# A change to a kernel

A Trainium2 kernel in raw Bass for eight cores. Each change is traced through the code before it is run; then its result is given, and at the end why.

## The inputs

From the reference program:

~~~python
kernel_name = 'mk_seq_preln_d1_jaxref_2048_846929'
def setup_inputs(seed: int = 0):
    np.random.seed(seed)
    _w = jnp.asarray
    def _L0_attn_setup():
        import jax, jax.numpy as jnp
        import numpy as np
        B, T, D, S = (4, 4096, 2048, 2048)
        EPS = 1e-05
        def _rmsnorm(x, w, eps):
            var = jnp.mean(jnp.square(x), axis=-1, keepdims=True)
            return x * jax.lax.rsqrt(var + eps) * w
        def _linear_scan(f, z):
            def step(h, fz):
                f_t, z_t = fz
                h = f_t * h + z_t
                return (h, h)
            h0 = jnp.zeros((f.shape[0], f.shape[2]), dtype=f.dtype)
            fT = jnp.swapaxes(f, 0, 1)
            zT = jnp.swapaxes(z, 0, 1)
            _, hs = jax.lax.scan(step, h0, (fT, zT))
            return jnp.swapaxes(hs, 0, 1)
        key = jax.random.key(seed)
        ks = jax.random.split(key, 10)
        sd = 1.0 / np.sqrt(D)
        ss = 1.0 / np.sqrt(S)
        return {'x': jax.random.normal(ks[0], (B, T, D), dtype=jnp.float32), 'rms_w': jnp.ones((D,), dtype=jnp.float32), 'Wf_w': jax.random.uniform(ks[1], (S, D), minval=-sd, maxval=sd, dtype=jnp.float32), 'Wf_b': jax.random.uniform(ks[2], (S,), minval=-sd, maxval=sd, dtype=jnp.float32), 'Wzg_w': jax.random.uniform(ks[3], (S, D), minval=-sd, maxval=sd, dtype=jnp.float32), 'Wz_w': jax.random.uniform(ks[4], (S, D), minval=-sd, maxval=sd, dtype=jnp.float32), 'Wga_w': jax.random.uniform(ks[5], (S, D), minval=-sd, maxval=sd, dtype=jnp.float32), 'Wgb_w': jax.random.uniform(ks[6], (S, D), minval=-sd, maxval=sd, dtype=jnp.float32), 'Wout_w': jax.random.uniform(ks[7], (D, S), minval=-ss, maxval=ss, dtype=jnp.float32), 'Wout_b': jax.random.uniform(ks[8], (D,), minval=-ss, maxval=ss, dtype=jnp.float32)}
    _L0_attn_in = _L0_attn_setup()
    def _L0_ffn_setup():
        import jax, jax.numpy as jnp
        import numpy as np
        TOPK = 2
        key = jax.random.key(seed)
        ks = jax.random.split(key, 6)
        B, T, H, S, r, ad = (2, 4096, 2048, 32, 16, 32)
        h = jax.random.normal(ks[0], (B, T, H), dtype=jnp.float32)
        Wr = jax.random.normal(ks[1], (S, H), dtype=jnp.float32) * 0.02
        U = jax.random.normal(ks[2], (S, H, r), dtype=jnp.float32) * 0.02
        V = jax.random.normal(ks[3], (S, r, H), dtype=jnp.float32) * 0.02
        attr = jax.random.normal(ks[4], (S, ad), dtype=jnp.float32) * 0.02
        Wa = jax.random.normal(ks[5], (1, ad), dtype=jnp.float32) * 0.02
        return {'h': h, 'Wr': Wr, 'U': U, 'V': V, 'attr': attr, 'Wa': Wa}
    _L0_ffn_in = _L0_ffn_setup()
    _d = {
        "L0_attn_x": _L0_attn_in["x"],
        "L0_attn_rms_w": _L0_attn_in["rms_w"],
        "L0_attn_Wf_w": _L0_attn_in["Wf_w"],
        "L0_attn_Wf_b": _L0_attn_in["Wf_b"],
        "L0_attn_Wzg_w": _L0_attn_in["Wzg_w"],
        "L0_attn_Wz_w": _L0_attn_in["Wz_w"],
        "L0_attn_Wga_w": _L0_attn_in["Wga_w"],
        "L0_attn_Wgb_w": _L0_attn_in["Wgb_w"],
        "L0_attn_Wout_w": _L0_attn_in["Wout_w"],
        "L0_attn_Wout_b": _L0_attn_in["Wout_b"],
        "L0_ffn_Wr": _L0_ffn_in["Wr"],
        "L0_ffn_U": _L0_ffn_in["U"],
        "L0_ffn_V": _L0_ffn_in["V"],
        "L0_ffn_attr": _L0_ffn_in["attr"],
        "L0_ffn_Wa": _L0_ffn_in["Wa"],
    }
    _x0 = _d["L0_attn_x"]
    _d["L0_attn_x"] = jax.random.normal(jax.random.fold_in(jax.random.key(seed), 1), (8, 2048, 2048), dtype=_x0.dtype)
    del _x0
    return _d
~~~

## The kernel

This version passes the check below. Parts that the changes do not touch are left out, as marked.

~~~python
import numpy as np
from contextlib import ExitStack
import concourse.bass as bass
import concourse.mybir as mybir
from concourse.bass_utils import run_bass_kernel_spmd
F32 = mybir.dt.float32
BF16 = mybir.dt.bfloat16
AF = mybir.ActivationFunctionType
ALU = mybir.AluOpType
AX = mybir.AxisListType
EPS = 1e-5
D = T = S = 2048
NE, R, AD = 32, 16, 32
KD = 16
NC = 16
NJ = 8
H = 512
GA, GB, ZG, Z, F = range(5)
A11, S3, A12, A22, S1, S2, S4 = range(7)
B11, T4, B21, B22, T1, T2, T3 = range(7)
BANK_A, BANK_D, BANK_B, BANK_C = range(4)
PRODUCTS = (("P1", A11, B11, BANK_A), ("P6", S2, T2, BANK_D), ("P7", S3, T3, BANK_B),
            ("P5", S1, T1, BANK_C), ("P2", A12, B21, BANK_A), ("P4", A22, T4, BANK_B),
            ("P3", S4, B22, BANK_C))
BANK_OF = {"11": BANK_A, "22": BANK_D, "21": BANK_B, "12": BANK_C}
STEPS = [(p, b, sc) for p, b in ((GA, 0), (GB, 0), (GA, 1), (GB, 1), (ZG, 0), (ZG, 1), (Z, 0), (Z, 1), (F, 0), (F, 1))
         for sc in range(2)]
NS = len(STEPS)
GROUPS = [(0, p, 1) for p in range(5)]
GROUPS += [(j, p, i) for j in range(1, NJ)
           for p, i in ((GA, 0), (GA, 1), (GB, 0), (GB, 1), (ZG, 0), (ZG, 1), (Z, 0), (F, 0), (Z, 1), (F, 1))]
NG = len(GROUPS)
WHEN = {key: g for g, key in enumerate(GROUPS)}
SET_OF = [5 + g if j == 0 else 5 * j + 5 + p for g, (j, p, i) in enumerate(GROUPS)]
NSET = SET_OF[-1] + 1
FIRST = {m: SET_OF.index(m) for m in range(5, NSET)}
LAST = {m: NG - 1 - SET_OF[::-1].index(m) for m in range(5, NSET)}
SUMS_IN = {FIRST[m] - (1 if m <= 10 or m % 5 == F else 2): m for m in range(6, NSET)}
def v_bank(c, n):
    return n if c >= NC - 3 else (4, 5, 6, 4)[n]
def step_bank(h):
    return 2 * ((h // 2) % 2) + h % 2
def base_of(g):
    return 4 * ((g + 1) % 2)
def quarter(step):
    return str(step[1] + 1) + str(step[2] + 1)
def tr_bank(c):
    return 4 + 2 * (c % 2)
def dve_blocks(c):
    return 8 * (c % 2)
class Signal:
    def __init__(self, sem, known, step=1):
        self.sem, self.known, self.step = sem, known, step
        self.n = 0
        self.table = {}
    def mark(self, *key):
        self.n += self.step
        self.table[key] = self.n
        return self.step
    def at(self, *key):
        return self.known[key] if self.known else self.step
def build_program():
    return emit_program(emit_program({})[1])[0]
def emit_program(tables):
    nc = bass.Bass("TRN2", target_bir_lowering=False)
    x_h = nc.dram_tensor("x", [T, D], F32, kind="ExternalInput")
    wp_h = nc.dram_tensor("wp", [5 * NJ * 128, 4096], F32, kind="ExternalInput")
    wo_h = nc.dram_tensor("wo", [4 * 128, KD * 512], F32, kind="ExternalInput")
    u_h = nc.dram_tensor("u", [128, KD * 512], F32, kind="ExternalInput")
    v_h = nc.dram_tensor("v", [128, 4 * D], F32, kind="ExternalInput")
    wr_h = nc.dram_tensor("wr", [128, KD * NE], F32, kind="ExternalInput")
    rmsfb_h = nc.dram_tensor("rmsfb", [128, 2 * KD], F32, kind="ExternalInput")
    woutb_h = nc.dram_tensor("woutb", [1, D], F32, kind="ExternalInput")
    attwa_h = nc.dram_tensor("attwa", [AD, NE + 128], F32, kind="ExternalInput")
    id_h = nc.dram_tensor("idm", [128, 128], F32, kind="ExternalInput")
    out_h = nc.dram_tensor("out", [T, D], F32, kind="ExternalOutput")
    wob_h = nc.dram_tensor("wob", [4 * 128, KD * 512], BF16, kind="Internal")
    ub_h = nc.dram_tensor("ub", [128, KD * 512], BF16, kind="Internal")
    vb_h = nc.dram_tensor("vb", [128, 4 * D], BF16, kind="Internal")
    gs_h = nc.dram_tensor("gs", [8 * 128, 14 * 256], BF16, kind="Internal")
    es = ExitStack()
    E = es.enter_context
    aop = E(nc.sbuf_tensor("aop", [128, 2 * 7 * 8 * H], BF16))
    wset = E(nc.sbuf_tensor("wset", [128, 3 * 7 * 1024], BF16))
    cu = E(nc.sbuf_tensor("cu", [128, 6 * H], F32))
    sg = E(nc.sbuf_tensor("sg", [128, 2 * 2 * 1024], BF16))
    og = E(nc.sbuf_tensor("og", [128, 2 * 2 * 1024], BF16))
    zb = E(nc.sbuf_tensor("zb", [128, 2 * 2 * 1024], BF16))
    fh = E(nc.sbuf_tensor("fh", [128, 4 * 1024], BF16))
    idbf = E(nc.sbuf_tensor("idbf", [128, 128], BF16))
    rmsfb = E(nc.sbuf_tensor("rmsfb_s", [128, 2 * KD], F32))
    wr_sb = E(nc.sbuf_tensor("wr_sb", [128, KD * NE], BF16))
    attwa = E(nc.sbuf_tensor("attwa_s", [AD, NE + 128], F32))
    bout3 = E(nc.sbuf_tensor("bout3", [128, 512], F32))
    awb = E(nc.sbuf_tensor("awb", [128, NE], F32))
    s0 = E(nc.sbuf_tensor("s0", [128, 2], BF16))
    stats = E(nc.sbuf_tensor("stats", [128, 2 * 24], F32))
    lnp = E(nc.sbuf_tensor("lnp", [128, NC * 12], F32))
    l2 = E(nc.sbuf_tensor("l2", [128, 2 * 8], F32))
    rt = E(nc.sbuf_tensor("rt", [128, 2 * 16], F32))
    top8 = E(nc.sbuf_tensor("top8", [128, 2 * 8], F32))
    zap = E(nc.sbuf_tensor("zap", [128, 2 * NE], F32))
    msk = E(nc.sbuf_tensor("msk", [128, 2 * NE], F32))
    pexp = E(nc.sbuf_tensor("pexp", [128, 2 * NE], F32))
    g0 = E(nc.sbuf_tensor("g0", [128, 2 * NE], F32))
    junk = E(nc.sbuf_tensor("junk", [128, 2 * NE], F32))
    ps = [E(nc.psum_tensor(f"ps{i}", [128, 512], F32)) for i in range(8)]
    rmsw, wfb = rmsfb[:, 0:KD], rmsfb[:, KD:2 * KD]
    def a_op(i, op):
        return aop[:, (i * 7 + op) * 8 * H:(i * 7 + op + 1) * 8 * H]
    def w_op(m, op):
        return wset[:, ((m % 3) * 7 + op) * 1024:((m % 3) * 7 + op + 1) * 1024]
    def c_u(g, k):
        return cu[:, ((g % 2) * 3 + k) * H:((g % 2) * 3 + k + 1) * H]
    def block_of(buf, i, q):
        off = (i * 2 + int(q[1]) - 1) * 1024 + (int(q[0]) - 1) * H
        return buf[:, off:off + H]
    def state_of(buf, i, b):
        return buf[:, (i * 2 + b) * 1024:(i * 2 + b + 1) * 1024]
    def fb_of(q):
        off = (int(q[1]) - 1) * 1024 + (int(q[0]) - 1) * H
        return fh[:, off:off + H]
# ... lines 123 to 127 left out
    u_sb = aop1[:, 8192:16384]
    v_sb = aop1[:, 16384:24576]
    h2t = [aop0[:, 24576:26624], aop0[:, 26624:28672]]
    x1 = [aop1[:, 24576:28672].bitcast(F32), cu[:, 0:2048], wset[:, 17408:21504].bitcast(F32),
          zb[:].bitcast(F32)]
    bout = [wset[:, 3584 + n * 1024:4608 + n * 1024].bitcast(F32) for n in range(3)] + [bout3[:]]
    gin = [wset[:, 0:3584], wset[:, 13312:16896]]
    h2 = [sg[:, 0:2048], wset[:, 11264:13312]]
    gu = [sg[:, 2048:2560], sg[:, 2560:3072]]
    xin2 = [wset[:, 7168:11264].bitcast(F32), fh[:].bitcast(F32)]
    gut = [cu[:, 2048:2304].bitcast(BF16), cu[:, 2304:2560].bitcast(BF16)]
    psb = [p[:].bitcast(BF16) for p in ps]
    sc_ps = ps[7][:, 0:NE]
    gut_ps = psb[7][:, 512:1024]
    signals = {}
    def signal(name, step=1):
        signals[name] = Signal(E(nc.semaphore(name)), tables.get(name, {}), step)
        return signals[name]
    rms_ld = signal("rms_ld", 16)
    att_ld = signal("att_ld", 16)
    idbf_ld = signal("idbf_ld", 16)
    wr_ld = signal("wr_ld", 16)
    x_ld = [signal(f"x_ld{b}", 16) for b in range(6)]
    w_ld = [signal(f"w_ld{s}", 16) for s in range(3)]
    cast_st = signal("cast_st", 16)
    g_st = [signal(f"g_st{b}", 16) for b in range(4)]
    wo_ld = [signal(f"wo_ld{n}", 16) for n in range(4)]
    uv_ld = [signal(f"uv_ld{n}", 16) for n in range(2)]
    b_ld = signal("b_ld", 16)
    g_ld = [signal(f"g_ld{b}", 16) for b in range(2)]
    x2_ld = [signal(f"x2_ld{b}", 16) for b in range(2)]
    h2t_ld = [signal(f"h2t_ld{b}", 16) for b in range(2)]
    out_st = [signal(f"out_st{b}", 16) for b in range(4)]
    pe_aw = signal("pe_aw")
    pe_tr = signal("pe_tr")
    pe_prod = signal("pe_prod")
    pe_wout = signal("pe_wout")
    pe_h2t = signal("pe_h2t")
    pe_route = signal("pe_route")
    pe_v = signal("pe_v")
    pool_xn = signal("pool_xn")
    act_aw = signal("act_aw")
    act_ln = signal("act_ln")
    act_ev = signal("act_ev")
    act_c1 = signal("act_c1")
    act_gate = signal("act_gate")
    act_bias = signal("act_bias")
    act_ln2 = signal("act_ln2")
    act_route = signal("act_route")
    dve_init = signal("dve_init")
    dve_ln = signal("dve_ln")
    dve_ev = signal("dve_ev")
    dve_ssum = signal("dve_ssum")
    dve_tsum = signal("dve_tsum")
    dve_u = signal("dve_u")
    dve_gate = signal("dve_gate")
    dve_x1 = signal("dve_x1")
    dve_ln2 = signal("dve_ln2")
    dve_route = signal("dve_route")
    dve_out = signal("dve_out")
    def pool_program(e):
        def load_w(m):
            if m in (3, 4, 5, 6, 7):
                e.wait_ge(pe_prod.sem, pe_prod.at("step", m - 3, 1, 1))
            elif m >= 8:
                e.wait_ge(pe_prod.sem, pe_prod.at(LAST[m - 3], "P3"))
            n = m if m < 5 else m - 5
            e.dma_start(out=wset[:, (m % 3) * 7168:(m % 3) * 7168 + 4096],
                        in_=wp_h[n * 128:(n + 1) * 128, :]).then_inc(w_ld[m % 3].sem, w_ld[m % 3].mark(m))
        def xn_of(c):
            w = lnp[:, c * 12:(c + 1) * 12]
            e.wait_ge(x_ld[c % 6].sem, x_ld[c % 6].at(c))
            e.wait_ge(act_ln.sem, act_ln.at("shift", c))
            if c >= 3:
                e.wait_ge(pe_tr.sem, pe_tr.at(c - 3))
            e.tensor_scalar(xn0[c % 3], xin0[c % 6], w[:, 7:8], w[:, 10:11], ALU.mult, ALU.add
                            ).then_inc(pool_xn.sem, pool_xn.mark(c))
        e.dma_start(out=idbf[:], in_=id_h[:, :]).then_inc(idbf_ld.sem, idbf_ld.mark("all"))
        e.wait_ge(x_ld[1].sem, x_ld[1].at(1))
        load_w(0)
# ... lines 208 to 213 left out
        for m in range(5, NSET):
            load_w(m)
            if m == 8:
                e.dma_start(out=wr_sb[:], in_=wr_h[:, :]).then_inc(wr_ld.sem, wr_ld.mark("all"))
            if 12 <= m < 28 and m % 4 == 0:
                q = (m - 12) // 4
# ... lines 220 to 223 left out
            if m == 32:
                e.dma_start(out=vb_h[:, :], in_=v_h[:, :]).then_inc(cast_st.sem, cast_st.mark("all"))
    def sync_program(e):
        def load_x(c):
            if c >= 6:
                e.wait_ge(pool_xn.sem, pool_xn.at(c - 6))
            e.dma_start(out=xin0[c % 6], in_=x_h[c * 128:(c + 1) * 128, :]
                        ).then_inc(x_ld[c % 6].sem, x_ld[c % 6].mark(c))
        for c in range(NC):
            load_x(c)
        gs_v = gs_h.ap().rearrange("(q p) (k t) -> p q k t", p=128, t=256)
        for j in range(NJ - 1):
            for i in range(2):
                for b in range(2):
                    e.wait_ge(dve_gate.sem, dve_gate.at(j, i, "gated", b))
                    e.dma_start(out=gs_v[:, 4 * i:4 * i + 4, 2 * j + b, :],
                                in_=state_of(og, i, b).rearrange("p (q t) -> p q t", q=4)
                                ).then_inc(g_st[2 * i + b].sem, g_st[2 * i + b].mark(j))
        for b in range(2):
            e.wait_ge(g_st[b].sem, g_st[b].at(NJ - 2))
        e.wait_ge(pe_prod.sem, pe_prod.at(LAST[NSET - 3], "P3"))
        load_g(e, 0)
        e.dma_start(out=wset[:, 3584:6656].bitcast(F32), in_=woutb_h[:, 0:1536].to_broadcast([128, 1536])
                    ).then_inc(b_ld.sem, b_ld.mark("012"))
        e.dma_start(out=bout[3], in_=woutb_h[:, 1536:2048].to_broadcast([128, 512])
                    ).then_inc(b_ld.sem, b_ld.mark("all"))
        e.wait_ge(pe_prod.sem, pe_prod.at(LAST[NSET - 2], "P3"))
        load_x2(e, 0)
        e.wait_ge(pe_prod.sem, pe_prod.at(NG - 1, "P3"))
        e.dma_start(out=wo_sb[3], in_=wob_h[384:512, :]).then_inc(wo_ld[3].sem, wo_ld[3].mark("all"))
        e.dma_start(out=u_sb, in_=ub_h[:, :]).then_inc(uv_ld[0].sem, uv_ld[0].mark("all"))
        e.wait_ge(dve_gate.sem, dve_gate.at(NJ - 1, 1, "gated", 1))
        load_x2(e, 1)
        load_g(e, 1)
        e.dma_start(out=v_sb, in_=vb_h[:, :]).then_inc(uv_ld[1].sem, uv_ld[1].mark("all"))
        def h2t_dma(c):
            e.wait_ge(act_ln2.sem, act_ln2.at("h2", c))
            e.wait_ge(dve_ln2.sem, dve_ln2.at("h2", c))
            if c >= 2:
                e.wait_ge(pe_route.sem, pe_route.at(c - 2, "hu"))
            e.dma_start_transpose(out=h2t[c % 2].rearrange("p (k t) -> p k t", k=KD), in_=h2[c % 2]
                                  ).then_inc(h2t_ld[c % 2].sem, h2t_ld[c % 2].mark(c))
        for c in range(NC):
            if c + 2 < NC:
                e.wait_ge(dve_x1.sem, dve_x1.at(c, 3))
                load_x2(e, c + 2)
            if c < NC - 2:
                h2t_dma(c)
            if c % 2 == 1 and c // 2 + 2 < 8:
                e.wait_ge(pe_wout.sem, pe_wout.at(c, 3))
                if c == 3:
                    for b in range(2, 4):
                        e.wait_ge(g_st[b].sem, g_st[b].at(NJ - 2))
                load_g(e, c // 2 + 2)
            if c >= 2:
                store_out(e, c - 2)
        store_out(e, NC - 2)
        for n in range(4):
            e.wait_ge(dve_out.sem, dve_out.at(NC - 1, n))
            e.dma_start(out=out_h[(NC - 1) * 128:NC * 128, n * 512:(n + 1) * 512],
                        in_=x1[(NC - 1) % 4][:, n * 512:(n + 1) * 512]
                        ).then_inc(out_st[(NC - 1) % 4].sem, out_st[(NC - 1) % 4].mark(NC - 1))
        for c in range(NC - 4, NC):
            e.wait_ge(out_st[c % 4].sem, out_st[c % 4].at(c))
    def load_x2(e, c):
        e.dma_start(out=xin2[c % 2], in_=x_h[c * 128:(c + 1) * 128, :]
                    ).then_inc(x2_ld[c % 2].sem, x2_ld[c % 2].mark(c))
    def load_g(e, q):
        e.dma_start(out=gin[q % 2], in_=gs_h[q * 128:(q + 1) * 128, :]
                    ).then_inc(g_ld[q % 2].sem, g_ld[q % 2].mark(q))
    def store_out(e, c):
        e.wait_ge(dve_out.sem, dve_out.at(c, 3))
        e.dma_start(out=out_h[c * 128:(c + 1) * 128, :], in_=x1[c % 4]
                    ).then_inc(out_st[c % 4].sem, out_st[c % 4].mark(c))
    def wait_evac(e, c):
        if dve_blocks(c):
            e.wait_ge(dve_ev.sem, dve_ev.at(c))
        e.wait_ge(act_ev.sem, act_ev.at(c, KD - 1))
    def tensor_program(e):
        def transpose_x(c):
            e.wait_ge(pool_xn.sem, pool_xn.at(c))
            if c >= 2:
                wait_evac(e, c - 2)
            for k in range(KD):
                ins = e.transpose(psb[tr_bank(c) + k // 8][:, (k % 8) * 128:(k % 8 + 1) * 128],
                                  xn0[c % 3][:, k * 128:(k + 1) * 128], idbf[:])
            ins.then_inc(pe_tr.sem, pe_tr.mark(c))
        def step(h):
            p, b, sc = STEPS[h]
            if b == 0 and sc == 0:
                e.wait_ge(w_ld[p % 3].sem, w_ld[p % 3].at(p))
            if h >= 4:
                free(0, STEPS[h - 4][0], 0, quarter(STEPS[h - 4]))
            out = ps[step_bank(h)][:]
            for k in range(KD):
                ins = e.matmul(out, w_op(p, ((B11, T4), (B21, B22))[k // 8][sc])[:, (k % 8) * 128:(k % 8 + 1) * 128],
                               a_op(0, ((A11, A12), (S3, A22))[b][k // 8])[:, (k % 8) * H:(k % 8 + 1) * H],
                               start=(k == 0), stop=(k == KD - 1))
            ins.then_inc(pe_prod.sem, pe_prod.mark("step", p, b, sc))
        def product(g, name, op, wop, bank):
            j, p, i = GROUPS[g]
            m = SET_OF[g]
            out = ps[base_of(g) + bank][:]
            for kk in range(8):
                ins = e.matmul(out, w_op(m, wop)[:, kk * 128:(kk + 1) * 128],
                               a_op(i, op)[:, kk * H:(kk + 1) * H],
                               start=(kk == 0 and name in ("P1", "P6", "P7", "P5")), stop=(kk == 7),
                               skip_group_check=True)
            ins.then_inc(pe_prod.sem, pe_prod.mark(g, name))
        def free(j, p, i, q):
            if p in (GA, ZG, F):
                e.wait_ge(act_gate.sem, act_gate.at(j, p, i, q))
            else:
                e.wait_ge(dve_gate.sem, dve_gate.at(j, p, i, q))
        def bank_free(g, q):
            if g == 1:
                h = NS - 4 + BANK_OF[q]
                free(0, STEPS[h][0], 0, quarter(STEPS[h]))
            elif g >= 2:
                free(*GROUPS[g - 2], q)
        e.wait_ge(idbf_ld.sem, idbf_ld.at("all"))
        for c in range(4):
            transpose_x(c)
        for h in range(NS):
# ... lines 348 to 351 left out
            if h == 17:
                e.wait_ge(att_ld.sem, att_ld.at("all"))
                wait_evac(e, NC - 1)
                e.matmul(ps[7][:, 0:NE], attwa[:, NE:NE + 128], attwa[:, 0:NE], start=True, stop=True
                         ).then_inc(pe_aw.sem, pe_aw.mark("all"))
            if 4 + h < NC:
                transpose_x(4 + h)
        for g in range(NG):
            j, p, i = GROUPS[g]
            m = SET_OF[g]
            for name, op, wop, bank in PRODUCTS:
                if name == "P1":
# ... lines 364 to 367 left out
                    bank_free(g, "11")
                elif name == "P6":
                    e.wait_ge(dve_tsum.sem, dve_tsum.at(m, "T2"))
                    if g in (0, 5):
                        e.wait_ge(dve_ssum.sem, dve_ssum.at(i, "S2"))
                    bank_free(g, "22")
                elif name == "P7":
                    e.wait_ge(dve_tsum.sem, dve_tsum.at(m, "T3"))
                    if g in (0, 5):
                        e.wait_ge(dve_ssum.sem, dve_ssum.at(i, "S3"))
                    bank_free(g, "21")
                elif name == "P5":
                    if g == 0:
                        e.wait_ge(act_aw.sem, act_aw.at("all"))
                    bank_free(g, "12")
                elif name == "P2":
                    e.wait_ge(act_c1.sem, act_c1.at(g))
                elif name == "P4":
                    e.wait_ge(dve_tsum.sem, dve_tsum.at(m, "T4"))
                    e.wait_ge(dve_u.sem, dve_u.at(g, "u3"))
                elif name == "P3":
                    if g in (0, 5):
                        e.wait_ge(dve_ssum.sem, dve_ssum.at(i, "S4"))
                    e.wait_ge(dve_u.sem, dve_u.at(g, "22"))
                product(g, name, op, wop, bank)
        e.wait_ge(wr_ld.sem, wr_ld.at("all"))
        def transpose_gu(c):
            e.wait_ge(dve_route.sem, dve_route.at(c, "gu"))
            for k in range(4):
                ins = e.transpose(gut_ps[:, k * 128:(k + 1) * 128], gu[c % 2][:, k * 128:(k + 1) * 128], idbf[:])
            ins.then_inc(pe_route.sem, pe_route.mark(c, "gut"))
        def v_of(c, ns):
            e.wait_ge(act_route.sem, act_route.at(c, "gut"))
            for n in ns:
                if c == NC - 3:
                    e.wait_ge(dve_x1.sem, dve_x1.at(NC - 1, n))
                elif c > NC - 3:
                    e.wait_ge(dve_out.sem, dve_out.at(c - 1, n))
                elif n == 3:
                    e.wait_ge(dve_out.sem, dve_out.at(c, 0))
                for k in range(4):
                    ins = e.matmul(ps[v_bank(c, n)][:], gut[c % 2][:, k * 128:(k + 1) * 128],
                                   v_sb[:, k * D + n * 512:k * D + (n + 1) * 512],
                                   start=(k == 0), stop=(k == 3))
                ins.then_inc(pe_v.sem, pe_v.mark(c, n))
        def transpose_h2(c):
            e.wait_ge(act_ln2.sem, act_ln2.at("h2", c))
            e.wait_ge(dve_ln2.sem, dve_ln2.at("h2", c))
            e.wait_ge(dve_out.sem, dve_out.at(NC - 4, 3))
            for k in range(KD):
                ins = e.transpose(psb[4 + k // 8][:, (k % 8) * 128:(k % 8 + 1) * 128],
                                  h2[c % 2][:, k * 128:(k + 1) * 128], idbf[:])
            ins.then_inc(pe_h2t.sem, pe_h2t.mark(c))
        def scores_and_u(c):
            if c < NC - 2:
                e.wait_ge(h2t_ld[c % 2].sem, h2t_ld[c % 2].at(c))
                if c >= 1:
                    e.wait_ge(dve_out.sem, dve_out.at(c - 1, 2))
            else:
                e.wait_ge(dve_ln2.sem, dve_ln2.at("h2t", c))
                e.wait_ge(act_ln2.sem, act_ln2.at("h2t", c))
            if c >= 1:
                e.wait_ge(dve_route.sem, dve_route.at(c - 1, "gu"))
            ht = h2t[c % 2]
            for k in range(KD):
                ins = e.matmul(sc_ps, ht[:, k * 128:(k + 1) * 128], wr_sb[:, k * NE:(k + 1) * NE],
                               start=(k == 0), stop=(k == KD - 1))
            ins.then_inc(pe_route.sem, pe_route.mark(c, "sc"))
            for k in range(KD):
                ins = e.matmul(ps[6][:], ht[:, k * 128:(k + 1) * 128], u_sb[:, k * 512:(k + 1) * 512],
                               start=(k == 0), stop=(k == KD - 1))
            ins.then_inc(pe_route.sem, pe_route.mark(c, "hu"))
        for c in range(NC - 1):
            wout(e, c, 0)
            wout(e, c, 1)
            if c >= 2:
                transpose_gu(c - 2)
            wout(e, c, 2)
            if c == 2:
                e.wait_ge(uv_ld[1].sem, uv_ld[1].at("all"))
            if c >= 2:
                v_of(c - 2, range(4))
            wout(e, c, 3)
            if c == 1:
                e.wait_ge(uv_ld[0].sem, uv_ld[0].at("all"))
            if c >= 1:
                scores_and_u(c - 1)
        wout(e, NC - 1, 0)
        transpose_gu(NC - 3)
        wout(e, NC - 1, 1)
        transpose_h2(NC - 2)
        wout(e, NC - 1, 2)
        wout(e, NC - 1, 3)
        scores_and_u(NC - 2)
        v_of(NC - 3, range(4))
        transpose_h2(NC - 1)
        transpose_gu(NC - 2)
        v_of(NC - 2, range(1))
        scores_and_u(NC - 1)
        v_of(NC - 2, range(1, 3))
        transpose_gu(NC - 1)
        v_of(NC - 2, range(3, 4))
        v_of(NC - 1, range(4))
    def wout(e, c, n):
        if c == 0:
            e.wait_ge(wo_ld[n].sem, wo_ld[n].at("all"))
        if c % 2 == 0 and n == 0:
            e.wait_ge(g_ld[(c // 2) % 2].sem, g_ld[(c // 2) % 2].at(c // 2))
        e.wait_ge(act_bias.sem, act_bias.at(c, n))
        gt = gin[(c // 2) % 2]
        for k in range(KD):
            if k == KD - 2 and n == 0 and c in (0, 8):
                e.wait_ge(dve_gate.sem, dve_gate.at(NJ - 1, c // 8, "gated", 1))
            if k < KD - 2:
                tokens = gt[:, k * 256 + (c % 2) * 128:k * 256 + (c % 2 + 1) * 128]
            else:
                tokens = state_of(og, c // 8, k - KD + 2)[:, (c % 8) * 128:(c % 8 + 1) * 128]
            ins = e.matmul(ps[n][:], tokens,
                           wo_sb[n][:, k * 512:(k + 1) * 512], start=False, stop=(k == KD - 1),
                           skip_group_check=True)
        ins.then_inc(pe_wout.sem, pe_wout.mark(c, n))
    def scalar_program(e):
        def scale_of(c):
            w = lnp[:, c * 12:(c + 1) * 12]
            e.wait_ge(dve_ln.sem, dve_ln.at("stat", c))
            e.activation(w[:, 4:6], w[:, 2:4], AF.Ln).then_inc(act_ln.sem, act_ln.mark("ln", c))
            e.wait_ge(act_ln.sem, act_ln.at("ln", c))
            e.activation(w[:, 6:8], w[:, 4:6], AF.Exp, scale=-0.5).then_inc(act_ln.sem, act_ln.mark("rs", c))
            e.wait_ge(act_ln.sem, act_ln.at("rs", c))
            e.activation(w[:, 9:11], w[:, 6:8], AF.Identity, scale=w[:, 11:12]
                         ).then_inc(act_ln.sem, act_ln.mark("shift", c))
        def evac_of(c):
            i, half, t0 = c // 8, (c // 4) % 2, (c % 4) * 128
            e.wait_ge(pe_tr.sem, pe_tr.at(c))
            for k in range(dve_blocks(c), KD):
                dst = a_op(i, (A11, A12, S3, A22)[2 * half + k // 8])
                e.activation(dst[:, (k % 8) * H + t0:(k % 8) * H + t0 + 128],
                             psb[tr_bank(c) + k // 8][:, (k % 8) * 128:(k % 8 + 1) * 128], AF.Identity,
                             scale=rmsw[:, k:k + 1]).then_inc(act_ev.sem, act_ev.mark(c, k))
        def bias_of(c, n):
            if c > 0:
                e.wait_ge(dve_x1.sem, dve_x1.at(c - 1, n))
            e.activation(ps[n][:], bout[n], AF.Identity,
                         bias=lnp[:, c * 12 + 9:c * 12 + 10]).then_inc(act_bias.sem, act_bias.mark(c, n))
        def gate_of(j, p, i, q, bank):
            if p == F:
                blk = 2 * j + int(q[1]) - 1
                if (j, i) != (0, 0):
                    jp, ip = (j, 0) if i else (j - 1, 1)
                    e.wait_ge(dve_gate.sem, dve_gate.at(jp, ip, "scan", int(q[1]) - 1))
                e.activation(fb_of(q), bank[:], AF.Sigmoid, bias=wfb[:, blk:blk + 1]
                             ).then_inc(act_gate.sem, act_gate.mark(j, p, i, q))
                return
            if p == ZG:
                e.wait_ge(dve_gate.sem, dve_gate.at(j, GB, i, q))
            elif j > 0:
                e.wait_ge(dve_gate.sem, dve_gate.at(j - 1, Z, i, q))
            elif i == 1:
                e.wait_ge(pe_tr.sem, pe_tr.at(NC - 1))
            e.activation(block_of(sg, i, q), bank[:], AF.Silu if p == GA else AF.Sigmoid
                         ).then_inc(act_gate.sem, act_gate.mark(j, p, i, q))
        def group_gate(g, q):
            if q == "11":
                e.wait_ge(pe_prod.sem, pe_prod.at(g, "P2"))
            else:
                e.wait_ge(dve_u.sem, dve_u.at(g, q))
            gate_of(*GROUPS[g], q, ps[base_of(g) + BANK_OF[q]])
        e.dma_start(out=rmsfb[:], in_=rmsfb_h[:, :]).then_inc(rms_ld.sem, rms_ld.mark("all"))
        e.dma_start(out=attwa[:], in_=attwa_h[:, :]).then_inc(att_ld.sem, att_ld.mark("all"))
        e.wait_ge(dve_init.sem, dve_init.at("junk"))
        e.activation(junk[:, 1:2], junk[:, 0:1], AF.Exp)
        for c in range(5):
            scale_of(c)
            if c == 1:
                e.wait_ge(rms_ld.sem, rms_ld.at("all"))
            if c >= 1:
                evac_of(c - 1)
        for h in range(NS):
# ... lines 546 to 550 left out
            if sc == 1 and p in (GA, ZG, F):
                for k in (h - 1, h):
                    e.wait_ge(pe_prod.sem, pe_prod.at("step", *STEPS[k]))
                    gate_of(0, p, 0, quarter(STEPS[k]), ps[step_bank(k)])
        e.wait_ge(pe_aw.sem, pe_aw.at("all"))
        e.activation(awb[:], ps[7][:, 0:NE], AF.Sigmoid).then_inc(act_aw.sem, act_aw.mark("all"))
        for g in range(NG):
            gates = GROUPS[g][1] in (GA, ZG, F)
# ... lines 559 to 562 left out
            if g == NG - 2:
                for n in range(3):
                    if n == 0:
                        e.wait_ge(cast_st.sem, cast_st.at("all"))
                        e.wait_ge(pe_prod.sem, pe_prod.at(NG - 3, "P3"))
                    e.dma_start(out=wo_sb[n], in_=wob_h[n * 128:(n + 1) * 128, :]
                                ).then_inc(wo_ld[n].sem, wo_ld[n].mark("all"))
            if gates:
                group_gate(g, "22")
                group_gate(g, "11")
                if g == NG - 1:
                    e.wait_ge(b_ld.sem, b_ld.at("all"))
                    for q in ("22", "11", "21", "12"):
                        e.wait_ge(dve_gate.sem, dve_gate.at(NJ - 1, Z, 1, q))
# ... lines 577 to 580 left out
        def h2_of(c):
            w = l2[:, (c % 2) * 8:(c % 2 + 1) * 8]
            e.wait_ge(dve_ln2.sem, dve_ln2.at("stat", c))
            e.activation(w[:, 3:4], w[:, 2:3], AF.Ln).then_inc(act_ln2.sem, act_ln2.mark("ln", c))
            e.wait_ge(act_ln2.sem, act_ln2.at("ln", c))
            e.activation(w[:, 4:5], w[:, 3:4], AF.Exp, scale=-0.5).then_inc(act_ln2.sem, act_ln2.mark("rs", c))
            e.wait_ge(act_ln2.sem, act_ln2.at("rs", c))
            e.activation(w[:, 5:6], w[:, 6:7], AF.Identity, scale=w[:, 4:5]
                         ).then_inc(act_ln2.sem, act_ln2.mark("shift", c))
            e.wait_ge(act_ln2.sem, act_ln2.at("shift", c))
            if c >= 2:
                e.wait_ge(h2t_ld[c % 2].sem, h2t_ld[c % 2].at(c - 2))
            e.activation(h2[c % 2][:, 0:1024], x1[c % 4][:, 0:1024], AF.Identity,
                         bias=w[:, 5:6], scale=w[:, 4:5]).then_inc(act_ln2.sem, act_ln2.mark("h2", c))
        def gut_of(c):
            e.wait_ge(pe_route.sem, pe_route.at(c, "gut"))
            if c >= 2:
                e.wait_ge(pe_v.sem, pe_v.at(c - 2, 3))
            e.activation(gut[c % 2], gut_ps, AF.Identity).then_inc(act_route.sem, act_route.mark(c, "gut"))
        def h2t_of(c):
            e.wait_ge(pe_h2t.sem, pe_h2t.at(c))
            if c >= 2:
                e.wait_ge(pe_route.sem, pe_route.at(c - 2, "hu"))
            e.activation(h2t[c % 2][:, 1024:2048], psb[5], AF.Identity
                         ).then_inc(act_ln2.sem, act_ln2.mark("h2t", c))
        def exp_of(c):
            r = rt[:, (c % 2) * 16:(c % 2 + 1) * 16]
            e.wait_ge(dve_route.sem, dve_route.at(c, "msk"))
            e.activation(pexp[:, (c % 2) * NE:(c % 2 + 1) * NE], sc_ps, AF.Exp,
                         bias=r[:, 0:1], accum_out=r[:, 1:2]).then_inc(act_route.sem, act_route.mark(c, "exp"))
        for c in range(NC - 1):
            if c >= 1:
                bias_of(c, 3)
            bias_of(c + 1, 0)
            bias_of(c + 1, 1)
            if c >= 2:
                gut_of(c - 2)
            bias_of(c + 1, 2)
            h2_of(c)
            if c >= 1:
                exp_of(c - 1)
        bias_of(NC - 1, 3)
        gut_of(NC - 3)
        h2t_of(NC - 2)
        h2_of(NC - 1)
        exp_of(NC - 2)
        h2t_of(NC - 1)
        gut_of(NC - 2)
        exp_of(NC - 1)
        gut_of(NC - 1)
    def vector_program(e):
        def stats_of(c):
            w = lnp[:, c * 12:(c + 1) * 12]
            st = stats[:, (c % 2) * 24:(c % 2 + 1) * 24]
            x = xin0[c % 6]
            e.wait_ge(x_ld[c % 6].sem, x_ld[c % 6].at(c))
            for q in range(4):
                e.bn_stats(st[:, 6 * q:6 * q + 6], x[:, q * 512:(q + 1) * 512]
                           ).then_inc(dve_ln.sem, dve_ln.mark("bns", c, q))
            e.wait_ge(dve_ln.sem, dve_ln.n)
            e.bn_aggr(w[:, 0:2], st).then_inc(dve_ln.sem, dve_ln.mark("aggr", c))
            e.wait_ge(dve_ln.sem, dve_ln.n)
            e.tensor_scalar(w[:, 3:4], w[:, 1:2], 1.0 + EPS, EPS * EPS, ALU.mult, ALU.add
                            ).then_inc(dve_ln.sem, dve_ln.mark("var", c))
            e.tensor_scalar_add(w[:, 2:3], w[:, 1:2], EPS).then_inc(dve_ln.sem, dve_ln.mark("var1", c))
            e.tensor_scalar_mul(w[:, 11:12], w[:, 0:1], -1.0).then_inc(dve_ln.sem, dve_ln.mark("stat", c))
        def evac_of(c):
            i, half, t0 = c // 8, (c // 4) % 2, (c % 4) * 128
            if not dve_blocks(c):
                return
            dst = a_op(i, S3 if half else A11).rearrange("p (k t) -> p k t", k=8)[:, :, t0:t0 + 128]
            e.wait_ge(pe_tr.sem, pe_tr.at(c))
            e.tensor_tensor(dst, psb[tr_bank(c)].rearrange("p (k t) -> p k t", k=8),
                            rmsw[:, 0:8].rearrange("p (k o) -> p k o", o=1).to_broadcast([128, 8, 128]),
                            ALU.mult).then_inc(dve_ev.sem, dve_ev.mark(c))
        def s_sums_12(i):
            wait_evac(e, 8 * i + 6)
            wait_evac(e, 8 * i + 7)
            e.wait_ge(pool_xn.sem, pool_xn.at(NC - 1))
            e.tensor_tensor(a_op(i, S1), a_op(i, S3), a_op(i, A22), ALU.add
                            ).then_inc(dve_ssum.sem, dve_ssum.mark(i, "S1"))
            e.wait_ge(dve_ssum.sem, dve_ssum.n)
            e.tensor_tensor(a_op(i, S2), a_op(i, S1), a_op(i, A11), ALU.subtract
                            ).then_inc(dve_ssum.sem, dve_ssum.mark(i, "S2"))
            e.wait_ge(dve_ssum.sem, dve_ssum.n)
        def s_sums_34(i):
            if i == 0:
                e.wait_ge(pe_prod.sem, pe_prod.at("step", F, 1, 1))
            e.tensor_tensor(a_op(i, S3), a_op(i, A11), a_op(i, S3), ALU.subtract
                            ).then_inc(dve_ssum.sem, dve_ssum.mark(i, "S3"))
            e.tensor_tensor(a_op(i, S4), a_op(i, A12), a_op(i, S2), ALU.subtract
                            ).then_inc(dve_ssum.sem, dve_ssum.mark(i, "S4"))
        def t_sums(m):
            e.wait_ge(w_ld[m % 3].sem, w_ld[m % 3].at(m))
            e.tensor_tensor(w_op(m, T1), w_op(m, T4), w_op(m, B11), ALU.subtract).then_inc(dve_tsum.sem, dve_tsum.mark(m, "T1"))
            e.tensor_tensor(w_op(m, T3), w_op(m, B22), w_op(m, T4), ALU.subtract).then_inc(dve_tsum.sem, dve_tsum.mark(m, "T3"))
            e.wait_ge(dve_tsum.sem, dve_tsum.n)
            e.tensor_tensor(w_op(m, T2), w_op(m, B22), w_op(m, T1), ALU.subtract).then_inc(dve_tsum.sem, dve_tsum.mark(m, "T2"))
            e.wait_ge(dve_tsum.sem, dve_tsum.n)
            e.tensor_tensor(w_op(m, T4), w_op(m, B21), w_op(m, T2), ALU.subtract).then_inc(dve_tsum.sem, dve_tsum.mark(m, "T4"))
        def gate_of(j, p, i, q, bank):
            if j == 0 and i == 1:
                e.wait_ge(pe_tr.sem, pe_tr.at(NC - 1))
            if p == GB:
# ... lines 685 to 687 left out
                dst = block_of(og, i, q)
            else:
                e.wait_ge(act_gate.sem, act_gate.at(j, ZG, i, q))
                dst = block_of(zb, i, q)
            e.tensor_tensor(dst, bank[:], block_of(sg, i, q), ALU.mult
                            ).then_inc(dve_gate.sem, dve_gate.mark(j, p, i, q))
        def group_gate(g, q):
            if q == "11":
                e.wait_ge(pe_prod.sem, pe_prod.at(g, "P2"))
            else:
                e.wait_ge(dve_u.sem, dve_u.at(g, q))
            gate_of(*GROUPS[g], q, ps[base_of(g) + BANK_OF[q]])
        def scan(j, i, b):
            e.wait_ge(act_gate.sem, act_gate.at(j, F, i, "2" + str(b + 1)))
            e.wait_ge(act_gate.sem, act_gate.at(j, F, i, "1" + str(b + 1)))
            e.wait_ge(dve_gate.sem, dve_gate.n)
            e.tensor_tensor_scan(fh[:, (2 + b) * 1024:(3 + b) * 1024], fh[:, b * 1024:(b + 1) * 1024],
                                 state_of(zb, i, b), s0[:, b:b + 1] if i else 0.0, ALU.mult, ALU.add
                                 ).then_inc(dve_gate.sem, dve_gate.mark(j, i, "scan", b))
        def gated(j, i, b):
            e.wait_ge(dve_gate.sem, dve_gate.at(j, i, "scan", b))
            hb = fh[:, (2 + b) * 1024:(3 + b) * 1024]
            if i == 0:
                e.tensor_copy(s0[:, b:b + 1], hb[:, 1023:1024]).then_inc(dve_gate.sem, dve_gate.mark(j, i, "state", b))
            e.tensor_tensor(state_of(og, i, b), state_of(og, i, b), hb, ALU.mult
                            ).then_inc(dve_gate.sem, dve_gate.mark(j, i, "gated", b))
        e.memset(junk[:], 0.0).then_inc(dve_init.sem, dve_init.mark("junk"))
        for c in range(5):
            stats_of(c)
            if c == 2:
                e.wait_ge(rms_ld.sem, rms_ld.at("all"))
            if c >= 2:
                evac_of(c - 1)
# ... lines 721 to 736 left out
        for g in range(NG):
# ... lines 738 to 740 left out
            c1, u2, u3 = c_u(g, 0), c_u(g, 1), c_u(g, 2)
            jp, pp, ip = GROUPS[g - 1] if g > 0 else (0, F, 0)
            after = pp == F
            e.wait_ge(pe_prod.sem, pe_prod.at(g, "P6"))
# ... lines 745 to 771 left out
            if g == 2:
                s_sums_34(0)
            if p == F:
                scan(j, i, 0)
        lnp3 = lnp[:].rearrange("p (c w) -> p c w", w=12)
        e.tensor_scalar_add(lnp3[:, :, 8:9], lnp3[:, :, 6:7], 1.0).then_inc(dve_ln.sem, dve_ln.mark("one"))
        scan(NJ - 1, 1, 1)
        gated(NJ - 1, 1, 0)
        gated(NJ - 1, 1, 1)
        e.wait_ge(dve_ln.sem, dve_ln.at("one"))
        def x1_of(c, n):
            cols = slice(n * 512, (n + 1) * 512)
            st = stats[:, (c % 2) * 24:(c % 2 + 1) * 24]
            if n == 0:
                e.wait_ge(x2_ld[c % 2].sem, x2_ld[c % 2].at(c))
                if c >= 4:
                    e.wait_ge(out_st[c % 4].sem, out_st[c % 4].at(c - 4))
            e.wait_ge(pe_wout.sem, pe_wout.at(c, n))
            e.scalar_tensor_tensor(x1[c % 4][:, cols], xin2[c % 2][:, cols],
                                   lnp[:, c * 12 + 8:c * 12 + 9], ps[n][:], ALU.mult, ALU.add
                                   ).then_inc(dve_x1.sem, dve_x1.mark(c, n))
            e.wait_ge(dve_x1.sem, dve_x1.at(c, n))
            e.bn_stats(st[:, 6 * n:6 * n + 6], x1[c % 4][:, cols]
                       ).then_inc(dve_ln2.sem, dve_ln2.mark("bns", c, n))
        for c in range(NC - 1):
            x1_of(c, 0)
            x1_of(c, 1)
            x1_of(c, 2)
            if c >= 2:
                add_v(e, c - 2)
            x1_of(c, 3)
            norm2(e, c)
            if c >= 1:
                route_head(e, c - 1)
                route_tail(e, c - 1)
        x1_of(NC - 1, 0)
        x1_of(NC - 1, 1)
        h2t_half(e, NC - 2)
        x1_of(NC - 1, 2)
        x1_of(NC - 1, 3)
        norm2(e, NC - 1)
        route_head(e, NC - 2)
        route_tail(e, NC - 2)
        h2t_half(e, NC - 1)
        add_v(e, NC - 3)
        route_head(e, NC - 1)
        route_tail(e, NC - 1)
        add_v(e, NC - 2)
        add_v(e, NC - 1)
    def norm2(e, c):
        st = stats[:, (c % 2) * 24:(c % 2 + 1) * 24]
        w = l2[:, (c % 2) * 8:(c % 2 + 1) * 8]
        e.wait_ge(dve_ln2.sem, dve_ln2.n)
        if c >= 2:
            e.wait_ge(act_ln2.sem, act_ln2.at("h2", c - 2))
        e.bn_aggr(w[:, 0:2], st).then_inc(dve_ln2.sem, dve_ln2.mark("aggr", c))
        e.wait_ge(dve_ln2.sem, dve_ln2.n)
        e.tensor_scalar_add(w[:, 2:3], w[:, 1:2], EPS).then_inc(dve_ln2.sem, dve_ln2.mark("var", c))
        e.tensor_scalar_mul(w[:, 6:7], w[:, 0:1], -1.0).then_inc(dve_ln2.sem, dve_ln2.mark("stat", c))
        e.wait_ge(act_ln2.sem, act_ln2.at("shift", c))
        if c >= 2:
            e.wait_ge(h2t_ld[c % 2].sem, h2t_ld[c % 2].at(c - 2))
        e.tensor_scalar(h2[c % 2][:, 1024:2048], x1[c % 4][:, 1024:2048], w[:, 4:5], w[:, 5:6],
                        ALU.mult, ALU.add).then_inc(dve_ln2.sem, dve_ln2.mark("h2", c))
    def h2t_half(e, c):
        e.wait_ge(pe_h2t.sem, pe_h2t.at(c))
        if c >= 2:
            e.wait_ge(pe_route.sem, pe_route.at(c - 2, "hu"))
        e.tensor_copy(h2t[c % 2][:, 0:1024], psb[4]).then_inc(dve_ln2.sem, dve_ln2.mark("h2t", c))
    def route_head(e, c):
        b = c % 2
        r = rt[:, b * 16:(b + 1) * 16]
        t8, zp, mk = top8[:, b * 8:(b + 1) * 8], zap[:, b * NE:(b + 1) * NE], msk[:, b * NE:(b + 1) * NE]
        e.wait_ge(pe_route.sem, pe_route.at(c, "sc"))
        e.max(out=t8, in_=sc_ps).then_inc(dve_route.sem, dve_route.mark(c, "max"))
        e.wait_ge(dve_route.sem, dve_route.n)
        e.tensor_scalar_mul(r[:, 0:1], t8[:, 0:1], -1.0).then_inc(dve_route.sem, dve_route.mark(c, "negm"))
        e.memset(t8[:, 2:8], -1e30).then_inc(dve_route.sem, dve_route.mark(c, "two"))
        e.wait_ge(dve_route.sem, dve_route.n)
        e.match_replace(out=zp, in_to_replace=t8, in_values=sc_ps, imm_value=-1e30
                        ).then_inc(dve_route.sem, dve_route.mark(c, "zap"))
        e.wait_ge(dve_route.sem, dve_route.n)
        e.tensor_tensor(mk, zp, sc_ps, ALU.not_equal).then_inc(dve_route.sem, dve_route.mark(c, "msk"))
    def route_tail(e, c):
        b = c % 2
        r = rt[:, b * 16:(b + 1) * 16]
        mk, px, gg, jk = (t[:, b * NE:(b + 1) * NE] for t in (msk, pexp, g0, junk))
        e.wait_ge(dve_route.sem, dve_route.n)
        e.wait_ge(act_route.sem, act_route.at(c, "exp"))
        e.scalar_tensor_tensor(gg, px, 1.0, mk, ALU.mult, ALU.mult, accum_out=r[:, 2:3]
                               ).then_inc(dve_route.sem, dve_route.mark(c, "g0"))
        e.wait_ge(dve_route.sem, dve_route.n)
        e.scalar_tensor_tensor(jk, gg, 1.0, awb[:], ALU.mult, ALU.mult, accum_out=r[:, 3:4]
                               ).then_inc(dve_route.sem, dve_route.mark(c, "gaw"))
        e.scalar_tensor_tensor(r[:, 4:5], r[:, 1:2], 1e-8, r[:, 2:3], ALU.mult, ALU.add
                               ).then_inc(dve_route.sem, dve_route.mark(c, "den"))
        e.wait_ge(dve_route.sem, dve_route.n)
        e.reciprocal(r[:, 5:6], r[:, 4:5]).then_inc(dve_route.sem, dve_route.mark(c, "rec"))
        e.wait_ge(dve_route.sem, dve_route.n)
        e.tensor_scalar(r[:, 6:7], r[:, 3:4], r[:, 5:6], 0.2, ALU.mult, ALU.mult
                        ).then_inc(dve_route.sem, dve_route.mark(c, "gate"))
        e.wait_ge(dve_route.sem, dve_route.n)
        e.tensor_scalar(r[:, 7:8], r[:, 6:7], 0.9, r[:, 5:6], ALU.add, ALU.mult
                        ).then_inc(dve_route.sem, dve_route.mark(c, "rf"))
        e.wait_ge(dve_route.sem, dve_route.n)
        e.wait_ge(pe_route.sem, pe_route.at(c, "hu"))
        if c >= 2:
            e.wait_ge(pe_route.sem, pe_route.at(c - 2, "gut"))
        e.scalar_tensor_tensor(gu[b].rearrange("p (e r) -> p e r", r=R),
                               ps[6][:].rearrange("p (e r) -> p e r", r=R), r[:, 7:8],
                               gg.rearrange("p (e o) -> p e o", o=1).to_broadcast([128, NE, R]),
                               ALU.mult, ALU.mult).then_inc(dve_route.sem, dve_route.mark(c, "gu"))
    def add_v(e, c):
        for n in range(4):
            cols = slice(n * 512, (n + 1) * 512)
            e.wait_ge(pe_v.sem, pe_v.at(c, n))
            e.tensor_tensor(x1[c % 4][:, cols], x1[c % 4][:, cols], ps[v_bank(c, n)][:], ALU.add
                            ).then_inc(dve_out.sem, dve_out.mark(c, n))
    with es, nc.Block() as block:
        block.gpsimd(pool_program)
        block.scalar(scalar_program)
        block.sync(sync_program)
        block.tensor(tensor_program)
        block.vector(vector_program)
    return nc, {name: s.table for name, s in signals.items()}
def host_layouts(ins):
    order = ("Wga_w", "Wgb_w", "Wzg_w", "Wz_w", "Wf_w")
    f32 = lambda name: np.asarray(ins[name], dtype=np.float32)
    wp = np.empty((NJ, 5, 128, 2, 2, 8, 128), dtype=np.float32)
    for pr, name in enumerate(order):
        W = f32(f"L0_attn_{name}").reshape(NJ, 2, 128, 2, 8, 128)
        wp[:, pr] = W.transpose(0, 5, 3, 1, 4, 2)
    wp = wp.reshape(5 * NJ * 128, 4096)
    wo = np.ascontiguousarray(f32("L0_attn_Wout_w").reshape(4, 512, KD, 128).transpose(0, 3, 2, 1)
                              ).reshape(4 * 128, KD * 512)
# ... lines 907 to 918 left out
def kernel(**ins):
    x = np.asarray(ins["L0_attn_x"], dtype=np.float32)
    B = x.shape[0]
# ... lines 922 to 932 left out
~~~

## The check

Each version is built for the chip and then run in the instruction-level simulator with its race detector on. The run must end, and the outputs must be finite and agree with the reference within bounds. A version can fail by a data race, a semaphore race, a deadlock, NaN or inf, wrong values, a read of memory that it has not written, or a refusal by the build. The simulator fills memory that was never written with NaN and refuses most reads of bytes that still belong to an earlier tile.

## Change 1, to the kernel above

~~~diff
--- before.py
+++ after.py
@@ -157,6 +157,7 @@
     g_ld = [signal(f"g_ld{b}", 16) for b in range(2)]
     x2_ld = [signal(f"x2_ld{b}", 16) for b in range(2)]
     h2t_ld = [signal(f"h2t_ld{b}", 16) for b in range(2)]
+    gut_ld = [signal(f"gut_ld{b}", 16) for b in range(2)]
     out_st = [signal(f"out_st{b}", 16) for b in range(4)]
     pe_aw = signal("pe_aw")
     pe_tr = signal("pe_tr")
@@ -255,7 +256,6 @@
         e.wait_ge(dve_gate.sem, dve_gate.at(NJ - 1, 1, "gated", 1))
         load_x2(e, 1)
         load_g(e, 1)
-        e.dma_start(out=v_sb, in_=vb_h[:, :]).then_inc(uv_ld[1].sem, uv_ld[1].mark("all"))
         def h2t_dma(c):
             e.wait_ge(act_ln2.sem, act_ln2.at("h2", c))
             e.wait_ge(dve_ln2.sem, dve_ln2.at("h2", c))
@@ -263,12 +263,22 @@
                 e.wait_ge(pe_route.sem, pe_route.at(c - 2, "hu"))
             e.dma_start_transpose(out=h2t[c % 2].rearrange("p (k t) -> p k t", k=KD), in_=h2[c % 2]
                                   ).then_inc(h2t_ld[c % 2].sem, h2t_ld[c % 2].mark(c))
+        def gut_dma(c):
+            e.wait_ge(dve_route.sem, dve_route.at(c, "gu"))
+            if c >= 2:
+                e.wait_ge(pe_v.sem, pe_v.at(c - 2, 3))
+            e.dma_start_transpose(out=gut[c % 2].rearrange("p (k t) -> p k t", k=4), in_=gu[c % 2]
+                                  ).then_inc(gut_ld[c % 2].sem, gut_ld[c % 2].mark(c))
         for c in range(NC):
             if c + 2 < NC:
                 e.wait_ge(dve_x1.sem, dve_x1.at(c, 3))
                 load_x2(e, c + 2)
             if c < NC - 2:
                 h2t_dma(c)
+            if c == 0:
+                e.dma_start(out=v_sb, in_=vb_h[:, :]).then_inc(uv_ld[1].sem, uv_ld[1].mark("all"))
+            if 1 <= c < NC - 2:
+                gut_dma(c - 1)
             if c % 2 == 1 and c // 2 + 2 < 8:
                 e.wait_ge(pe_wout.sem, pe_wout.at(c, 3))
                 if c == 3:
@@ -397,7 +407,10 @@
                 ins = e.transpose(gut_ps[:, k * 128:(k + 1) * 128], gu[c % 2][:, k * 128:(k + 1) * 128], idbf[:])
             ins.then_inc(pe_route.sem, pe_route.mark(c, "gut"))
         def v_of(c, ns):
-            e.wait_ge(act_route.sem, act_route.at(c, "gut"))
+            if c < NC - 3:
+                e.wait_ge(gut_ld[c % 2].sem, gut_ld[c % 2].at(c))
+            else:
+                e.wait_ge(act_route.sem, act_route.at(c, "gut"))
             for n in ns:
                 if c == NC - 3:
                     e.wait_ge(dve_x1.sem, dve_x1.at(NC - 1, n))
@@ -421,9 +434,9 @@
         def scores_and_u(c):
             if c < NC - 2:
                 e.wait_ge(h2t_ld[c % 2].sem, h2t_ld[c % 2].at(c))
-                if c >= 1:
-                    e.wait_ge(dve_out.sem, dve_out.at(c - 1, 2))
             else:
+                if c == NC - 2:
+                    e.wait_ge(act_route.sem, act_route.at(NC - 3, "gut"))
                 e.wait_ge(dve_ln2.sem, dve_ln2.at("h2t", c))
                 e.wait_ge(act_ln2.sem, act_ln2.at("h2t", c))
             if c >= 1:
@@ -433,6 +446,8 @@
                 ins = e.matmul(sc_ps, ht[:, k * 128:(k + 1) * 128], wr_sb[:, k * NE:(k + 1) * NE],
                                start=(k == 0), stop=(k == KD - 1))
             ins.then_inc(pe_route.sem, pe_route.mark(c, "sc"))
+            if 1 <= c < NC - 2:
+                e.wait_ge(dve_out.sem, dve_out.at(c - 1, 2))
             for k in range(KD):
                 ins = e.matmul(ps[6][:], ht[:, k * 128:(k + 1) * 128], u_sb[:, k * 512:(k + 1) * 512],
                                start=(k == 0), stop=(k == KD - 1))
@@ -440,22 +455,20 @@
         for c in range(NC - 1):
             wout(e, c, 0)
             wout(e, c, 1)
-            if c >= 2:
-                transpose_gu(c - 2)
             wout(e, c, 2)
+            wout(e, c, 3)
             if c == 2:
                 e.wait_ge(uv_ld[1].sem, uv_ld[1].at("all"))
             if c >= 2:
                 v_of(c - 2, range(4))
-            wout(e, c, 3)
             if c == 1:
                 e.wait_ge(uv_ld[0].sem, uv_ld[0].at("all"))
             if c >= 1:
                 scores_and_u(c - 1)
         wout(e, NC - 1, 0)
-        transpose_gu(NC - 3)
         wout(e, NC - 1, 1)
         transpose_h2(NC - 2)
+        transpose_gu(NC - 3)
         wout(e, NC - 1, 2)
         wout(e, NC - 1, 3)
         scores_and_u(NC - 2)
@@ -613,15 +626,13 @@
                 bias_of(c, 3)
             bias_of(c + 1, 0)
             bias_of(c + 1, 1)
-            if c >= 2:
-                gut_of(c - 2)
             bias_of(c + 1, 2)
             h2_of(c)
             if c >= 1:
                 exp_of(c - 1)
         bias_of(NC - 1, 3)
+        h2t_of(NC - 2)
         gut_of(NC - 3)
-        h2t_of(NC - 2)
         h2_of(NC - 1)
         exp_of(NC - 2)
         h2t_of(NC - 1)
@@ -797,9 +808,9 @@
             x1_of(c, 0)
             x1_of(c, 1)
             x1_of(c, 2)
+            x1_of(c, 3)
             if c >= 2:
                 add_v(e, c - 2)
-            x1_of(c, 3)
             norm2(e, c)
             if c >= 1:
                 route_head(e, c - 1)
@@ -875,7 +886,9 @@
                         ).then_inc(dve_route.sem, dve_route.mark(c, "rf"))
         e.wait_ge(dve_route.sem, dve_route.n)
         e.wait_ge(pe_route.sem, pe_route.at(c, "hu"))
-        if c >= 2:
+        if 2 <= c < NC - 1:
+            e.wait_ge(gut_ld[c % 2].sem, gut_ld[c % 2].at(c - 2))
+        elif c == NC - 1:
             e.wait_ge(pe_route.sem, pe_route.at(c - 2, "gut"))
         e.scalar_tensor_tensor(gu[b].rearrange("p (e r) -> p e r", r=R),
                                ps[6][:].rearrange("p (e r) -> p e r", r=R), r[:, 7:8],
~~~

### Trace

1. The hunks in order.
 - Two semaphores `gut_ld0`, `gut_ld1`, step 16.
 - The `v_sb` load leaves the sync preamble.
 - New `gut_dma(c)`: an SP transpose from `gu[c % 2]` (in `sg`) to `gut[c % 2]` (in `cu`). The sync loop calls it for 0..12, and the `v_sb` load moves to trip 0.
 - `v_of` waits on `gut_ld` for c < 13, else on `act_route`.
 - In `scores_and_u` the `dve_out(c-1,2)` wait moves from before `sc` to before `hu`; c = 14 gains an `act_route(13,"gut")` wait.
 - PE loop: `transpose_gu` goes, and `wout(c,3)` precedes `v_of`. In the tail `transpose_gu(13)` follows `transpose_h2(14)`.
 - ACT loop: `gut_of` goes; in the tail `h2t_of(14)` precedes `gut_of(13)`.
 - DVE loop: `x1_of(c,3)` precedes `add_v(c-2)`.
 - `route_tail`: the reuse wait on `gu` becomes `gut_ld(c-2)` for 2..14 and PE `gut(13)` for 15.

2. Keys. The second emission looks each key up in its table. `gut_dma` marks 0..12. The readers are `v_of` for 0..12 and `route_tail` for c-2 = 0..12. PE marks `(13..15,"gut")`; `gut_of` reads those three, and `route_tail(15)` reads 13. `act_route` marks gut 13..15, read by `v_of(13..15)` and `scores_and_u(14)`. No lookup misses, and reordered marks take their counts from the table.

3. Legality and layout of the new DMA. It is issued from SP, from bf16 `gu` [128,512] into SBUF, viewed as [128,4,128]. `gut[0]` is `cu[:,2048:2304].bitcast(BF16)`, 512 elements wide, at byte 8192 of `cu`; `gut[1]` starts at byte 9216. Both offsets are multiples of 32, and 128 partitions is a multiple of 16. Block k holds `gu[:, k*128:...]` transposed, as `h2t` does for PE with the same view. `v_of` reads `gut[c % 2][:, k*128:(k+1)*128]`, the same place that PE plus ACT filled before.

4. Do two transposes corrupt each other? The Trainium skill's DMA page warns of two transposing streams, and counts all transposes issued from SP as one stream. `h2t_dma` and `gut_dma` are both on SP and no other engine issues one. The warning does not apply. The loads and stores beside them are plain copies.

5. First write of `gut` against the older uses of `cu`. Group 73 has g % 2 = 1, so its pieces span `cu[:,1536:3072]`, including the `gut` bytes. `gut_dma(0)` waits `dve_route.at(0,"gu")`, reached only after DVE's whole group loop, its norm of chunk 0, and PE's scores. Consumers of `cu` in group 73 lie before that chain. `x1[1]` is `cu[:,0:2048]`, disjoint.

6. Reuse of `gut`. `gut_dma(c)` waits `pe_v.at(c-2,3)`: `gut_dma(2)` waits `(0,3)`, `gut_dma(12)` waits `(10,3)`. ACT's `gut_of(13)` keeps its wait on `(11,3)`, and `gut_of(14)` on `(12,3)`. Each such PE mark follows PE's `gut_ld` wait, so the old DMA write has landed too.

7. Reuse of `gu`. `route_tail(2)` waits `gut_ld[0].at(0)` = 16 and `route_tail(14)` waits `gut_ld[0].at(12)` = 112 (seven transposes). `route_tail(15)` overwrites `gu[1]`, last read by PE's transpose of 13, and waits `pe_route.at(13,"gut")`. Closed on all sixteen.

8. Can two DMAs fill one `gut_ld` value? `gut_dma(c)` waits for gu(c), and DVE's gu(c) waits the full count of `gut_ld(c-2)`. PE's wait for c-2 is also covered, by `pe_v(c-2,3)`. One DMA is in flight per semaphore.

9. Is there a cycle? Trip c = 5.
 - PE: `wout(5,0..3)`, then `v_of(3)` needs `gut_ld(3)`, issued in sync trip 4 once gu(3) is done in DVE trip 4.
 - DVE trip 5: `x1_of(5,0..3)`, needing only wout; then `add_v(3)`; norm2(5); route(4).
 - `wout(5,3)` needs ACT's `bias_of(5,3)`, the first act of ACT trip 5, after `exp_of(3)`, met by DVE trip 4.
 - PE `scores_and_u(4)` needs `h2t_ld(4)` from sync trip 4, gu(3), then `dve_out(3,2)`, which needs v_of(3), earlier on PE.
 - Sync trip 5: `dve_x1(5,3)`, h2 of 5, then `gut_dma(4)` needing gu(4) of DVE trip 5 and `pe_v(2,3)` of PE trip 4.
 - `load_g` needs `pe_wout(5,3)`, and the store of chunk 3 needs `dve_out(3,3)`.
 Every dependence points to an earlier trip or an earlier place in this one.

10. Does the blocked SP queue starve a later load? `load_x2(c+2)` is first in trip c; x1(c+2) needs it two DVE trips later. `store_out(c-4)` sits in sync trip c-2, whose `gut_dma(c-3)` needs only DVE trip c-2, so x1(c,0)'s `out_st` wait is met. `load_g` in odd trip c serves PE trip c+3.

11. First trips. Sync trip 0 transposes h2 of chunk 0 and then loads `v_sb`; `gated(7,1,1)` was waited before on the same queue, as was `pe_prod(NG-1,"P3")`, so old readers of that part of `aop1` are finished. PE waits `uv_ld[1]` at c = 2 before `v_of(0)`. Sync trip 0 needs nothing from PE trip 2.

12. Bank 6. `hu(c)` now follows `dve_out(c-1,2)` directly, so `add_v`'s read of bank 6 is over. `v_of(c)` n = 2 overwrites hu(c) after `gut_ld(c)`, which follows gu(c), hu's reader. For c = 14 there is no such wait: `hu(13)` itself followed `dve_out(12,2)`, and gu(13) is waited before sc(14). `v_of(13)` uses banks 0..3.

13. Bank 7, where the `sc` wait moved. Readers of sc(c-1) are DVE's max, zap and not_equal and ACT's exp; `route_tail` waits for exp before gu(c-1), which PE waits before sc(c). In the loop no gut transpose uses the bank any more, so `dve_out` guarded only bank 6.

14. Banks 4 and 5. n = 3 of v_of(c) waits `dve_out(c,0)`. n = 1 follows the `dve_out(c-1,2)` wait of scores(c). For n = 0, is `add_v(c-1,3)` ordered? gu(c) comes after it on the DVE FIFO, behind several instructions with semaphore waits; the Vector page says a next op starts once the pipe empties, save for its early-start cases. Intervening norm and routing operations wait on results issued after the add, so that read lies well behind gu(c). The swap with `x1_of(c,3)` leaves those operations between them.

15. The tail. `transpose_gu(13)` writes bank 7 after gu(13), hence after exp(13). With the ACT swap, would sc(14) overwrite bank 7 while `gut_of(13)` reads it? The `h2t` wait alone no longer covers that, but `act_route.at(NC - 3, "gut")` does. ACT's `h2t_of(14)` needs `transpose_h2(14)`, now ahead on PE; `gut_of(13)` needs the next PE item. Both precede `scores_and_u(14)`. `h2_of(15)` needs x1(15,3), whose wout does not wait on ACT beyond `bias_of(15,3)`. For sc(15), `v_of(14, range(1))` has waited for gut 14.

16. The left-out parts of the ACT and pool programs concern the earlier phase or lie before the changed loop and are not needed. No fault survives. The riskiest new access is `gut_dma`'s write to `gut`, closed by `pe_v.at(c - 2, 3)` before it and `gut_ld[c % 2].at(c)` after it. The values are the same bf16 transposes as before, so the forecast is a pass.

Verdict before the run: it passes the check (chance of passing: 88 in 100).

### Result

The version passed the check. It also gave the right result on a Trainium2 chip.

## Why change 1 passed

A near version failed with a data race:

~~~text
PsumBankConflict: PSUM bank conflict (core 0): PE WRITE(ps7) and the earlier Activation READ(ps7) both use PSUM bank 7, partitions 0-31, and nothing orders them: the earlier instruction is Activation instruction #654 and engine PE is only synchronized with Activation instructions through #653.
Prior Instruction I-1607 : ACT Activation out=[dt.bfloat16@cu_set+4608:[[6144, 128], [1, 512]]] in=[dt.bfloat16@ps7_set+512:[[1024, 128], [1, 512]], 0, 1, 0] func=ActivationFunctionType.Identity  update:S[act_route]++1
[cut]
~~~

From that version to this one:

~~~diff
--- before.py
+++ after.py
@@ -435,7 +435,7 @@
             if c < NC - 2:
                 e.wait_ge(h2t_ld[c % 2].sem, h2t_ld[c % 2].at(c))
-                if c >= 1:
-                    e.wait_ge(dve_out.sem, dve_out.at(c - 1, 2))
             else:
+                if c == NC - 2:
+                    e.wait_ge(act_route.sem, act_route.at(NC - 3, "gut"))
                 e.wait_ge(dve_ln2.sem, dve_ln2.at("h2t", c))
                 e.wait_ge(act_ln2.sem, act_ln2.at("h2t", c))
@@ -447,4 +447,6 @@
                                start=(k == 0), stop=(k == KD - 1))
             ins.then_inc(pe_route.sem, pe_route.mark(c, "sc"))
+            if 1 <= c < NC - 2:
+                e.wait_ge(dve_out.sem, dve_out.at(c - 1, 2))
             for k in range(KD):
                 ins = e.matmul(ps[6][:], ht[:, k * 128:(k + 1) * 128], u_sb[:, k * 512:(k + 1) * 512],
@@ -808,7 +810,7 @@
             x1_of(c, 2)
             x1_of(c, 3)
-            norm2(e, c)
             if c >= 2:
                 add_v(e, c - 2)
+            norm2(e, c)
             if c >= 1:
                 route_head(e, c - 1)
~~~

The riskiest place is bank 7 at the tail. `transpose_gu(13)` writes `gut_ps`, `gut_of(13)` reads it on ACT, and `scores_and_u(14)` then rewrites the bank through `sc_ps`. PE's own `v_of(13)`, which waits for that read, comes after `scores_and_u(14)`.

Before the change ACT ran `gut_of(13)` ahead of `h2t_of(14)`, so PE's wait on `act_ln2.at("h2t", c)` covered both. The change swaps them; that wait then ends one ACT instruction short. `e.wait_ge(act_route.sem, act_route.at(NC - 3, "gut"))` restores the order.

The near version has no such wait. Its message names an ACT read at `ps7_set+512`, written to `cu_set+4608`, which is `gut[1]`, with `update:S[act_route]`. It is instruction #654 and PE is synchronized through #653, which fits `h2t_of(14)` just before `gut_of(13)`. `gut_of(15)` also writes `gut[1]`, but no PE write to bank 7 follows it. The PE instruction is cut from the message; by the code it is an `sc` matmul for 14, since every later PE write to bank 7 comes after `v_of(13)` has waited for that read.

The rule is stated by the message and by the PSUM page of the Trainium skill: two engines on one bank and quadrant need a semaphore between them. Moving the `dve_out` wait and swapping `norm2` with `add_v` do not order this pair.

The trace in hindsight. Step 15 decided it, naming the swap and the wait that repairs the order.

Step 13 is false in "`dve_out` guarded only bank 6": `dve_out(c-1,2)` also follows the read of bank 5 for n = 1, which step 14 itself uses. Step 9 is false in "needing only wout": `x1_of(5,0)` also waits `x2_ld` for chunk 5 and `out_st` for chunk 1, which step 10 takes up. Step 10 is incomplete in "needs only DVE trip c-2": `gut_dma` also waits `pe_v.at(c - 2, 3)`, here chunk c-5, though `gu(c-3)` already implies it.

Step 5 ("Consumers of `cu`") and step 16 ("are not needed") rest partly on left-out lines, DVE's group loop among them. The simulator run settles steps 9 and 10 on a cycle and found no race in step 14's bank 4 order. The chip gave the right result with both SP transposes.

To carry over. When two evacuations on one engine are swapped, check each consumer on another engine that waited for the later one only: its wait may no longer cover the other read of the PSUM bank it rewrites.
